# A change to a kernel

A Trainium2 kernel in raw Bass for eight cores. Each change is traced through the code before it is run; then its result is given, and at the end why.

## The reference

~~~python
import numpy as np
import jax
import jax.numpy as jnp
def _softmax(x, axis=-1):
    return jax.nn.softmax(x, axis=axis)
def _gelu(x):
    return jax.nn.gelu(x, approximate=True)
def _silu(x):
    return jax.nn.silu(x)
def _sigmoid(x):
    return jax.nn.sigmoid(x)
def _layernorm(x, axis=-1, eps=1e-05):
    m = jnp.mean(x, axis=axis, keepdims=True)
    v = jnp.var(x, axis=axis, keepdims=True)
    return (x - m) / jnp.sqrt(v + eps)
def _scatter_add(tgt, idx, src, axis=0):
    return tgt.at[idx].add(src)
def _segment_sum(src, seg, n):
    return jax.ops.segment_sum(src, seg, n)
kernel_name = 'mk_adj_resnorm_d1_adj_r2_efff45'
def setup_inputs(seed: int=0):
    np.random.seed(seed)
    _w = jnp.asarray
    def _rec_inputs():
        import jax
        import jax.numpy as jnp
        _gk = jax.random.key(seed)
        x = -0.000929 + 1 * jax.random.normal(jax.random.fold_in(_gk, 1), (8192, 64), jnp.float32)
        _w = (1.0 + jnp.arange(8192, dtype=jnp.float32)) ** (-0.5)
        _w = _w / _w.mean()
        _pij = jnp.clip(0.000488281 * _w[:, None] * _w[None, :], 0.0, 1.0)
        _a = jax.random.uniform(jax.random.fold_in(_gk, 2), (8192, 8192)) < _pij
        _af = _a.astype(jnp.float32)
        adj = _af
        return (x, adj)
    x, adj = _rec_inputs()
    def _L0_gnn_setup():
        import jax, jax.numpy as jnp
        import numpy as np
        N, D_IN, D_OUT = (8192, 64, 64)
        AVG_DEG = 32.0
        L2_EPS = 1e-12
        key = jax.random.key(seed)
        kx, ka, kw, kb = jax.random.split(key, 4)
        X = jax.random.normal(kx, (N, D_IN), dtype=jnp.float32)
        adj = (jax.random.uniform(ka, (N, N)) < AVG_DEG / N).astype(jnp.float32)
        bound = 1.0 / np.sqrt(2 * D_IN)
        W = jax.random.uniform(kw, (2 * D_IN, D_OUT), dtype=jnp.float32, minval=-bound, maxval=bound)
        b = jax.random.uniform(kb, (D_OUT,), dtype=jnp.float32, minval=-bound, maxval=bound)
        return {'X': X, 'adj': adj, 'W': W, 'b': b}
    _L0_gnn_all = _L0_gnn_setup()
    _L0_gnn_in = {k: v for k, v in _L0_gnn_all.items() if k in ('W', 'b')}
    del _L0_gnn_all
    return {'x': x, 'adj': adj, 'L0_gnn_W': _L0_gnn_in['W'], 'L0_gnn_b': _L0_gnn_in['b']}
def reference(x, adj, L0_gnn_W, L0_gnn_b):
    import jax
    import jax.numpy as jnp
    def _L0_gnn_ref(X, adj, W, b):
        import jax, jax.numpy as jnp
        import numpy as np
        N, D_IN, D_OUT = (8192, 64, 64)
        AVG_DEG = 32.0
        L2_EPS = 1e-12
        deg = jnp.clip(jnp.sum(adj, axis=1, keepdims=True) + 1.0, 1.0, None)
        h_neigh = (adj @ X + X) / deg
        concat = jnp.concatenate([X, h_neigh], axis=1)
        z = concat @ W + b
        out = jax.nn.relu(z)
        norm = jnp.linalg.norm(out, axis=1, keepdims=True)
        return out / jnp.maximum(norm, L2_EPS)
    x = _layernorm(x + _L0_gnn_ref(x, adj, L0_gnn_W, L0_gnn_b), axis=-1)
    return x
_drawn_inputs = setup_inputs
def setup_inputs(seed=0):
    import zlib
    import numpy as np
    out = dict(_drawn_inputs(seed))
    spreads = {}
    factors = {'L0_gnn_b': 3.586}
    for name, (base, spread) in spreads.items():
        noise = np.random.default_rng([zlib.crc32(name.encode()), seed]).standard_normal(out[name].shape)
        drawn = base * np.exp(spread * noise) if base else spread * noise
        out[name] = jnp.asarray(drawn.astype(out[name].dtype))
    for name, factor in factors.items():
        out[name] = (out[name] * factor).astype(out[name].dtype)
    return out
~~~

## The kernel

This version passes the check below.

~~~python
from contextlib import ExitStack
import numpy as np
import concourse.bass as bass
from concourse import mybir
CORES = 8
N = 8192
D = 64
P = 128
NB = N // P
OWN = NB // CORES
BANK = 512
L2_EPS = 1e-12
LN_EPS = 1e-5
GROUPS = (4, 3, 1)
STEPS = ((2,) * 32, (2,) * 32, (2, 2) + (4,) * 14 + (2, 2))
LAST = len(GROUPS) - 1
BASE = [sum(GROUPS[:g]) for g in range(len(GROUPS))]
X_PARTS = 8
PART = NB // X_PARTS
SLOTS = 28
SUM_CHUNKS = 2
SUM_STEPS = SUM_CHUNKS * STEPS[0][0]
FOLDS = SUM_STEPS.bit_length() - 1
HALVES = (slice(0, P // 2), slice(P // 2, P))
ADD_OWN_AT = 5
TRANSPOSE_OWN_AT, SELF_PART_AT = 5, 6
TURN_AT = (8, 11, 15, 18, 22, 25, 29, 32)
PRODUCT_AT = (10, 13, 17, 20, 24, 27, 31, 34)
START_LAST_AT = 45
NEIGHBOURS_AT = (None, 3, 1)
DEGREES_AT = (None, 3, 5)
ENDING_AT = 4
assert sum(GROUPS) == OWN and all(sum(s) == NB for s in STEPS) and max(GROUPS) * P <= BANK
assert GROUPS[LAST] == 1 and SLOTS % SUM_CHUNKS == 0 and PART * D <= BANK and OWN <= PART
F32 = mybir.dt.float32
ALU = mybir.AluOpType
ACT = mybir.ActivationFunctionType
class Chunk:
    def __init__(self, index, group, number, first, steps, at):
        self.index, self.group, self.number, self.first, self.steps = index, group, number, first, steps
        self.cols = GROUPS[group] * P
        self.width = steps * self.cols
        self.at = at
        self.slot = index % SLOTS
        self.landing = 16 * (index // SLOTS + 1)
def plan_chunks():
    chunks, at = [], 0
    for g, steps in enumerate(STEPS):
        for number, s in enumerate(steps):
            chunks.append(Chunk(len(chunks), g, number, sum(steps[:number]), s, at))
            at += chunks[-1].width
    return chunks
CHUNKS = plan_chunks()
SLOT_WIDTH = max(c.width for c in CHUNKS)
GROUP_END = [1 + max(c.index for c in CHUNKS if c.group == g) for g in range(len(GROUPS))]
SUMMED = GROUP_END[LAST - 1]
assert len(CHUNKS) - SLOTS <= SUMMED
HIDDEN_STEPS = ("DEG", "Z", "EPS_DEG", "M", "Y", "EPS_M", "STATS", "MOMENTS", "INV_STD", "SHIFT")
LAST_STEPS = ("DEG", "Z", "NORM_SQ", "EPS_DEG", "M", "Y", "EPS_M", "STATS", "MOMENTS", "INV_STD", "OUT")
def step(group, name):
    return group * len(HIDDEN_STEPS) + (LAST_STEPS if group == LAST else HIDDEN_STEPS).index(name) + 1
def gnn_resnorm(nc: bass.Bass, x, adj, params, out):
    with ExitStack() as ctx:
        def sb(name, shape):
            return ctx.enter_context(nc.sbuf_tensor(name, shape, F32))
        def ps(name, shape):
            return ctx.enter_context(nc.psum_tensor(name, shape, F32))
        def sem(name):
            return ctx.enter_context(nc.semaphore(name))
        ring = sb("ring", [P, SLOTS, SLOT_WIDTH])
        x_sb = sb("x_sb", [P, NB, D])
        identity = sb("identity", [P, P])
        ones = sb("ones", [P, 1])
        params_sb = sb("params_sb", [P, 2 * D])
        w_neigh = params_sb[:, 0:D]
        w_self_b = params_sb[0:D + 1, D:2 * D]
        w_neigh_pair = sb("w_neigh_pair", [P, 2 * D])
        sums = [sb(f"sums{g}", [P, SUM_STEPS * n * P]) for g, n in enumerate(GROUPS[:LAST])]
        x_pairs = sb("x_pairs", [P, PART // 2, P])
        xw = sb("xw", [P, NB, D + 1])
        xT = sb("xT", [D + 1, OWN, P])
        hT = [sb(f"hT{g}", [P, n * P]) for g, n in enumerate(GROUPS[:LAST])]
        z_self = sb("z_self", [P, OWN, D])
        deg = sb("deg", [P, OWN])
        eps_deg = sb("eps_deg", [P, OWN])
        z = sb("z", [P, OWN, D])
        relu = sb("relu", [P, OWN, D])
        square = sb("square", [P, OWN, D])
        norm_sq = sb("norm_sq", [P, OWN])
        norm = sb("norm", [P, OWN])
        m = sb("m", [P, OWN])
        eps_m = sb("eps_m", [P, OWN])
        y = sb("y", [P, OWN, D])
        stats = sb("stats", [P, OWN, nc.vector.BN_STATS_DIM])
        moments = sb("moments", [P, OWN, nc.vector.BN_AGGR_DIM])
        std = sb("std", [P, OWN])
        inv_std = sb("inv_std", [P, OWN])
        shift = sb("shift", [P, OWN])
        out_sb = sb("out_sb", [P, OWN, D])
        hT_ps = [ps(f"hT_ps{g}", [P, BANK]) for g in range(LAST)]
        z_self_ps = ps("z_self_ps", [P, OWN, D])
        zn_ps = [ps(f"zn_ps{g}", [P, BANK]) for g in range(LAST)]
        deg_ps = ps("deg_ps", [P, BANK])
        last_ps = ps("last_ps", [P, BANK])
        x_pairs_ps = last_ps
        xw_ps = z_self_ps
        xT_ps = [hT_ps[1][0:D, :], zn_ps[1][0:D, :]]
        x_landed = [sem(f"x_landed{i}") for i in range(X_PARTS)]
        params_landed = sem("params_landed")
        pair_made = sem("pair_made")
        consts_set = sem("consts_set")
        ones_set = sem("ones_set")
        chunk_landed = [sem(f"chunk_landed{s}") for s in range(SLOTS)]
        chunk_multiplied = sem("chunk_multiplied")
        chunk_summed = sem("chunk_summed")
        x_pairs_made = sem("x_pairs_made")
        x_pairs_copied = sem("x_pairs_copied")
        xw_made = sem("xw_made")
        xw_copied = sem("xw_copied")
        xT_made = sem("xT_made")
        xT_copied = sem("xT_copied")
        z_self_made = sem("z_self_made")
        z_self_copied = sem("z_self_copied")
        hT_copied = sem("hT_copied")
        sums_folded = sem("sums_folded")
        deg_made = sem("deg_made")
        zn_made = sem("zn_made")
        tail_step = sem("tail_step")
        relu_made = sem("relu_made")
        norm_sq_made = sem("norm_sq_made")
        norm_made = sem("norm_made")
        std_made = sem("std_made")
        out_made = sem("out_made")
        out_stored = sem("out_stored")
        CONSTS = 5
        OUTS = 2
        def own(g):
            return range(BASE[g], BASE[g] + GROUPS[g])
        def cols(g):
            return slice(BASE[g], BASE[g] + GROUPS[g])
        def zn(g, k):
            if g == LAST:
                return last_ps[:, 0:D]
            return zn_ps[g][:, (k - BASE[g]) * D:(k - BASE[g] + 1) * D]
        block = ctx.enter_context(nc.Block())
        @block.sync
        def _(sp):
            for c in CHUNKS:
                if c.group == 0 and c.first % PART == 0:
                    i = c.first // PART
                    blocks = slice(i * PART, (i + 1) * PART)
                    sp.dma_start(x_sb[:, blocks, :], x[:, blocks, :]).then_inc(x_landed[i], 16)
                if c.index >= SLOTS:
                    sp.wait_ge(chunk_multiplied, c.index - SLOTS + 1)
                    sp.wait_ge(chunk_summed, c.index - SLOTS + 1)
                src = adj[c.at * P:(c.at + c.width) * P].rearrange("(p n) -> p n", p=P)
                sp.dma_start(ring[:, c.slot, 0:c.width], src).then_inc(chunk_landed[c.slot], 16)
            sp.wait_ge(tail_step, step(LAST, "OUT"))
            sp.dma_start(out[:, cols(LAST), :], out_sb[:, cols(LAST), :]).then_inc(out_stored, 16)
            sp.wait_ge(out_stored, 16 * OUTS)
        @block.gpsimd
        def _(pool):
            pool.memset(identity[:, :], 0.0).then_inc(consts_set, 1)
            pool.memset(ones[:, :], 1.0).then_inc(consts_set, 1)
            pool.memset(xw[:, :, D:D + 1], 1.0).then_inc(consts_set, 1)
            pool.memset(w_neigh_pair[:, :], 0.0).then_inc(consts_set, 1)
            pool.wait_ge(consts_set, CONSTS - 1)
            pool.affine_select(out=identity[:, :], in_=identity[:, :], compare_op=ALU.not_equal, fill=1.0,
                               base=0, pattern=[[-1, P]], channel_multiplier=1).then_inc(consts_set, 1)
        @block.scalar
        def _(act):
            act.dma_start(params_sb[:, :], params).then_inc(params_landed, 16)
            act.wait_ge(consts_set, CONSTS)
            act.wait_ge(params_landed, 16)
            for half in HALVES:
                nc.scalar.activation(w_neigh_pair[half, half], w_neigh[half, :], ACT.Copy).then_inc(pair_made, 1)
            act.wait_ge(xT_made, 1)
            for h, half in enumerate(xT_ps):
                blocks = slice(h * OWN // 2, (h + 1) * OWN // 2)
                nc.scalar.activation(xT[0:D, blocks, :], half.rearrange("d (k p) -> d k p", p=P),
                                     ACT.Copy).then_inc(xT_copied, 1)
            act.wait_ge(z_self_made, 1)
            nc.scalar.activation(z_self[:, :, :], z_self_ps[:, :, :], ACT.Copy).then_inc(z_self_copied, 1)
            def copy_xw(part):
                act.wait_ge(x_pairs_made, part + 1)
                if part:
                    act.wait_ge(xw_made, part)
                nc.scalar.activation(x_pairs[:, :, :], x_pairs_ps.rearrange("p (i n) -> p i n", n=P),
                                     ACT.Copy).then_inc(x_pairs_copied, 1)
                act.wait_ge(xw_made, part + 1)
                nc.scalar.activation(xw[:, part * PART:(part + 1) * PART, 0:D], xw_ps[:, :, :],
                                     ACT.Copy).then_inc(xw_copied, 1)
            def copy_hT(g):
                act.wait_ge(chunk_multiplied, GROUP_END[g])
                nc.scalar.activation(hT[g][:, :], hT_ps[g][:, 0:GROUPS[g] * P], ACT.Copy).then_inc(hT_copied, 1)
            def make_relu(g):
                act.wait_ge(tail_step, step(g, "Z"))
                nc.scalar.activation(relu[:, cols(g), :], z[:, cols(g), :], ACT.Relu).then_inc(relu_made, 1)
            def make_norm(g):
                nc.scalar.activation(norm[:, cols(g)], norm_sq[:, cols(g)], ACT.Sqrt).then_inc(norm_made, 1)
            def make_std(g):
                act.wait_ge(tail_step, step(g, "MOMENTS"))
                for k in own(g):
                    last = nc.scalar.activation(std[:, k:k + 1], moments[:, k, 1:2], ACT.Sqrt, bias=eps_m[:, k:k + 1])
                last.then_inc(std_made, 1)
            for part in range(X_PARTS):
                copy_xw(part)
            for g in range(LAST):
                copy_hT(g)
                make_relu(g)
                act.wait_ge(relu_made, g + 1)
                for k in own(g):
                    last = nc.scalar.activation(square[:, k, :], relu[:, k, :], ACT.Square,
                                                accum_out=norm_sq[:, k:k + 1])
                last.then_inc(norm_sq_made, 1)
                act.wait_ge(norm_sq_made, g + 1)
                make_norm(g)
                make_std(g)
                act.wait_ge(tail_step, step(g, "SHIFT"))
                for k in own(g):
                    last = nc.scalar.activation(out_sb[:, k, :], y[:, k, :], ACT.Identity, bias=shift[:, k:k + 1],
                                                scale=inv_std[:, k:k + 1])
                last.then_inc(out_made, 1)
            act.wait_ge(out_made, LAST)
            act.dma_start(out[:, 0:BASE[LAST], :], out_sb[:, 0:BASE[LAST], :]).then_inc(out_stored, 16)
            make_relu(LAST)
            act.wait_ge(tail_step, step(LAST, "NORM_SQ"))
            make_norm(LAST)
            make_std(LAST)
        @block.vector
        def _(dve):
            def add_chunks(c):
                n, part, width = SUM_CHUNKS, sums[c.group], SUM_CHUNKS * c.width
                for i in range(n):
                    dve.wait_ge(chunk_landed[c.slot + i], CHUNKS[c.index + i].landing)
                src = ring[:, c.slot:c.slot + n, 0:c.width]
                if c.number < 2 * n:
                    half, to = width // 2, c.number // n
                    nc.vector.tensor_tensor(part[:, to * half:(to + 1) * half], src[:, 0, :], src[:, 1, :],
                                            ALU.add).then_inc(chunk_summed, n)
                else:
                    dve.wait_ge(chunk_summed, c.index)
                    to = part[:, :].rearrange("p (i c) -> p i c", i=n)
                    nc.vector.tensor_tensor(to, to, src, ALU.add).then_inc(chunk_summed, n)
            def fold_sums(g):
                for f in range(FOLDS):
                    width = (SUM_STEPS >> f + 1) * GROUPS[g] * P
                    if f == 0:
                        dve.wait_ge(chunk_summed, GROUP_END[g])
                    else:
                        dve.wait_ge(sums_folded, g * FOLDS + f)
                    nc.vector.tensor_tensor(sums[g][:, 0:width], sums[g][:, 0:width], sums[g][:, width:2 * width],
                                            ALU.add).then_inc(sums_folded, 1)
            def after(g, name):
                dve.wait_ge(tail_step, step(g, name))
            def take_degree(g):
                if g == LAST:
                    dve.wait_ge(chunk_multiplied, GROUP_END[LAST])
                    nc.vector.tensor_scalar(deg[:, cols(g)], last_ps[:, D:D + 1], 1.0, None,
                                            ALU.max).then_inc(tail_step, 1)
                else:
                    dve.wait_ge(deg_made, g + 1)
                    nc.vector.tensor_scalar(deg[:, cols(g)], deg_ps[:, 0:GROUPS[g]], 1.0, 1.0, ALU.add,
                                            ALU.max).then_inc(tail_step, 1)
            def linear(g):
                if g == 0:
                    dve.wait_ge(z_self_copied, 1)
                after(g, "DEG")
                if g < LAST:
                    dve.wait_ge(zn_made, g + 1)
                for k in own(g):
                    last = nc.vector.scalar_tensor_tensor(out=z[:, k, :], in0=z_self[:, k, :],
                                                          scalar=deg[:, k:k + 1], in1=zn(g, k),
                                                          op0=ALU.mult, op1=ALU.add)
                last.then_inc(tail_step, 1)
                if g == LAST:
                    after(g, "Z")
                    for k in own(g):
                        last = nc.vector.scalar_tensor_tensor(out=square[:, k, :], in0=z[:, k, :], scalar=0.0,
                                                              in1=z[:, k, :], op0=ALU.max, op1=ALU.mult,
                                                              accum_out=norm_sq[:, k:k + 1])
                    last.then_inc(tail_step, 1)
                nc.vector.tensor_scalar(eps_deg[:, cols(g)], deg[:, cols(g)], L2_EPS, None,
                                        ALU.mult).then_inc(tail_step, 1)
            def take_norm(g):
                after(g, "EPS_DEG")
                dve.wait_ge(norm_made, g + 1)
                nc.vector.tensor_tensor(m[:, cols(g)], norm[:, cols(g)], eps_deg[:, cols(g)],
                                        ALU.max).then_inc(tail_step, 1)
            def residual(g):
                dve.wait_ge(relu_made, g + 1)
                after(g, "M")
                for k in own(g):
                    last = nc.vector.scalar_tensor_tensor(out=y[:, k, :], in0=x_sb[:, k, :], scalar=m[:, k:k + 1],
                                                          in1=relu[:, k, :], op0=ALU.mult, op1=ALU.add)
                last.then_inc(tail_step, 1)
                nc.vector.scalar_tensor_tensor(out=eps_m[:, cols(g)], in0=m[:, cols(g)], scalar=LN_EPS,
                                               in1=m[:, cols(g)], op0=ALU.mult,
                                               op1=ALU.mult).then_inc(tail_step, 1)
            def take_stats(g):
                after(g, "Y")
                for k in own(g):
                    last = nc.vector.bn_stats(stats[:, k, :], y[:, k, :])
                last.then_inc(tail_step, 1)
            def take_moments(g):
                after(g, "STATS")
                for k in own(g):
                    last = nc.vector.bn_aggr(moments[:, k, :], stats[:, k, :])
                last.then_inc(tail_step, 1)
            def invert_std(g):
                dve.wait_ge(std_made, g + 1)
                nc.vector.reciprocal(inv_std[:, cols(g)], std[:, cols(g)]).then_inc(tail_step, 1)
            def normalise(g):
                after(g, "INV_STD")
                if g == LAST:
                    for k in own(g):
                        last = nc.vector.tensor_scalar(out_sb[:, k, :], y[:, k, :], moments[:, k, 0:1],
                                                       inv_std[:, k:k + 1], ALU.subtract, ALU.mult)
                    last.then_inc(tail_step, 1)
                else:
                    nc.vector.scalar_tensor_tensor(out=shift[:, cols(g)], in0=moments[:, cols(g), 0],
                                                   scalar=-1.0, in1=inv_std[:, cols(g)], op0=ALU.mult,
                                                   op1=ALU.mult).then_inc(tail_step, 1)
            ending = (take_degree, linear, take_norm, residual, take_stats, take_moments, invert_std, normalise)
            nc.vector.memset(xT[D:D + 1, :, :], 1.0).then_inc(ones_set, 1)
            for c in CHUNKS[0:SUMMED:SUM_CHUNKS]:
                add_chunks(c)
                if c.number + SUM_CHUNKS == len(STEPS[c.group]):
                    fold_sums(c.group)
                at = (c.number - ENDING_AT) // SUM_CHUNKS
                if c.group and 0 <= at < len(ending):
                    ending[at](c.group - 1)
            for g in (LAST - 1, LAST):
                for stage in ending:
                    stage(g)
        @block.tensor
        def _(pe):
            def multiply(c):
                g = c.group
                for s in range(c.steps):
                    half, j = s % 2, c.first + s
                    last = nc.tensor.matmul(hT_ps[g][half * D:(half + 1) * D, 0:c.cols], x_sb[:, j, :],
                                            ring[:, c.slot, s * c.cols:(s + 1) * c.cols],
                                            start=(j < 2), stop=False, skip_group_check=True)
                last.then_inc(chunk_multiplied, 1)
            def multiply_last(c):
                for s in range(c.steps):
                    j = c.first + s
                    for nodes in HALVES:
                        at = s * c.cols + nodes.start
                        last = nc.tensor.matmul(last_ps[nodes, 0:D + 1], ring[:, c.slot, at:at + P // 2], xw[:, j, :],
                                                start=False, stop=(j == NB - 1), skip_group_check=True)
                last.then_inc(chunk_multiplied, 1)
            def start_last():
                pe.wait_ge(xw_copied, X_PARTS)
                nc.tensor.matmul(last_ps[:, 0:D + 1], identity[:, :], xw[:, BASE[LAST], :], start=True, stop=False,
                                 skip_group_check=True)
            def turn_x(part):
                if part:
                    pe.wait_ge(x_pairs_copied, part)
                for i in range(PART // 2):
                    j = part * PART + 2 * i
                    last = nc.tensor.matmul(x_pairs_ps[:, i * P:(i + 1) * P],
                                            x_sb[:, j:j + 2, :].rearrange("p j d -> p (j d)"), identity[:, :],
                                            start=(i == 0), stop=True, skip_group_check=True)
                last.then_inc(x_pairs_made, 1)
            def make_xw(part):
                pe.wait_ge(x_pairs_copied, part + 1)
                if part:
                    pe.wait_ge(xw_copied, part)
                else:
                    pe.wait_ge(z_self_copied, 1)
                    pe.wait_ge(pair_made, len(HALVES))
                for i in range(PART // 2):
                    last = nc.tensor.matmul(xw_ps[:, 2 * i:2 * i + 2, :].rearrange("p j d -> p (j d)"),
                                            x_pairs[:, i, :], w_neigh_pair[:, :], start=(i == 0), stop=True,
                                            skip_group_check=True)
                last.then_inc(xw_made, 1)
            def add_own(g):
                for k in own(g):
                    at = (k - BASE[g]) * P
                    nc.tensor.matmul(hT_ps[g][0:D, at:at + P], x_sb[:, k, :], identity[:, :],
                                     start=False, stop=False, skip_group_check=True)
            def transpose_own():
                for k in range(OWN):
                    h, at = divmod(k, OWN // 2)
                    last = nc.tensor.matmul(xT_ps[h][:, at * P:(at + 1) * P], x_sb[:, k, :], identity[:, :],
                                            start=True, stop=True)
                last.then_inc(xT_made, 1)
            def self_part():
                pe.wait_ge(params_landed, 16)
                pe.wait_ge(ones_set, 1)
                pe.wait_ge(xT_copied, len(xT_ps))
                for k in range(OWN):
                    last = nc.tensor.matmul(z_self_ps[:, k, :], xT[:, k, :], w_self_b, start=(k == 0), stop=True,
                                            skip_group_check=True)
                last.then_inc(z_self_made, 1)
            def neighbour_part(g):
                pe.wait_ge(hT_copied, g + 1)
                for k in own(g):
                    for nodes in HALVES:
                        at = (k - BASE[g]) * P + nodes.start
                        last = nc.tensor.matmul(zn(g, k)[nodes, :], hT[g][:, at:at + P // 2], w_neigh,
                                                start=(k == BASE[g]), stop=True, skip_group_check=True)
                last.then_inc(zn_made, 1)
            def degrees(g):
                if g:
                    pe.wait_ge(tail_step, step(g - 1, "DEG"))
                pe.wait_ge(sums_folded, (g + 1) * FOLDS)
                for k in range(GROUPS[g]):
                    for nodes in HALVES:
                        at = k * P + nodes.start
                        last = nc.tensor.matmul(deg_ps[nodes, k:k + 1], sums[g][:, at:at + P // 2], ones[:, :],
                                                start=(k == 0), stop=True, skip_group_check=True)
                last.then_inc(deg_made, 1)
            def between(c):
                g = c.group
                if g < LAST and c.number == ADD_OWN_AT:
                    add_own(g)
                if c.index == TRANSPOSE_OWN_AT:
                    transpose_own()
                if c.index == SELF_PART_AT:
                    self_part()
                if c.number == NEIGHBOURS_AT[g]:
                    neighbour_part(g - 1)
                if c.number == DEGREES_AT[g]:
                    degrees(g - 1)
                if c.index in TURN_AT:
                    turn_x(TURN_AT.index(c.index))
                if c.index in PRODUCT_AT:
                    make_xw(PRODUCT_AT.index(c.index))
                if c.index == START_LAST_AT:
                    start_last()
            pe.wait_ge(consts_set, CONSTS)
            for c in CHUNKS:
                if c.group == 0 and c.first % PART == 0:
                    pe.wait_ge(x_landed[c.first // PART], 16)
                if c.group == 1 and c.number == 0:
                    pe.wait_ge(xT_copied, len(xT_ps))
                pe.wait_ge(chunk_landed[c.slot], c.landing)
                if c.group < LAST:
                    multiply(c)
                else:
                    multiply_last(c)
                between(c)
def build_program():
    nc = bass.Bass("TRN2", target_bir_lowering=False)
    x = nc.dram_tensor("x", [P, NB, D], F32, kind="ExternalInput").ap()
    adj = nc.dram_tensor("adj", [OWN * P * N], F32, kind="ExternalInput").ap()
    params = nc.dram_tensor("params", [P, 2 * D], F32, kind="ExternalInput").ap()
    out = nc.dram_tensor("out", [P, OWN, D], F32, kind="ExternalOutput").ap()
    gnn_resnorm(nc, x, adj, params, out)
    return nc
def kernel(x, adj, L0_gnn_W, L0_gnn_b):
    from concourse.bass_utils import run_bass_kernel_spmd
    x, adj, w, b = (np.asarray(a) for a in (x, adj, L0_gnn_W, L0_gnn_b))
    params = np.zeros((P, 2 * D), w.dtype)
    params[0:D, 0:D] = params[D:2 * D, 0:D] = w[D:2 * D]
    params[0:D, D:2 * D], params[D, D:2 * D] = w[0:D], b
    in_maps = []
    for core in range(CORES):
        first = core * OWN * P
        x_core = np.roll(x, -first, axis=0).reshape(NB, P, D).transpose(1, 0, 2)
        rows = np.roll(adj[first:first + OWN * P], -first, axis=1).reshape(OWN, P, NB, P)
        flat = []
        for c in CHUNKS:
            part = rows[BASE[c.group]:BASE[c.group] + GROUPS[c.group], :, c.first:c.first + c.steps]
            flat.append(part.transpose(3, 2, 0, 1).reshape(-1))
        in_maps.append({"x": np.ascontiguousarray(x_core), "adj": np.concatenate(flat), "params": params})
    r = run_bass_kernel_spmd(build_program(), in_maps, core_ids=list(range(CORES)))
    return np.concatenate([r.results[core]["out"].transpose(1, 0, 2).reshape(OWN * P, D) for core in range(CORES)])
~~~

## The check

Each version is built for the chip and then run in the instruction-level simulator with its race detector on. The run must end, and the outputs must be finite and agree with the reference within bounds. A version can fail by a data race, a semaphore race, a deadlock, NaN or inf, wrong values, a read of memory that it has not written, or a refusal by the build. The simulator fills memory that was never written with NaN and refuses most reads of bytes that still belong to an earlier tile. The race detector takes semaphore waits and drains, with what follows from them, as order. Queue order serves between TensorE's matmuls and transposes, except in the row-tile case below; on another engine it does not order a compute instruction's write after an earlier compute instruction's read, whatever the distance. It also counts as data races, when nothing orders them, two engines on one PSUM bank and 32-partition quadrant, reads included; two matmuls from different row tiles of one tiling mode into one bank and quadrant; and two Pool instructions in which different Q7 cores both read or both write the same 16 partitions, the cores being counted from each operand's start partition. A wait on an engine's compute instruction covers its earlier compute instructions. Most reads of SBUF or PSUM bytes last written under another tensor's name are refused, padding included.

## Change 1, to the kernel above

~~~diff
--- before.py
+++ after.py
@@ -12,26 +12,25 @@
 L2_EPS = 1e-12
 LN_EPS = 1e-5
 GROUPS = (4, 3, 1)
-STEPS = ((2,) * 32, (2,) * 32, (2, 2) + (4,) * 14 + (2, 2))
+STEPS = ((4,) * 16, (4,) * 16, (2, 2) + (4,) * 14 + (2, 2))
 LAST = len(GROUPS) - 1
 BASE = [sum(GROUPS[:g]) for g in range(len(GROUPS))]
 X_PARTS = 8
 PART = NB // X_PARTS
-SLOTS = 28
-SUM_CHUNKS = 2
-SUM_STEPS = SUM_CHUNKS * STEPS[0][0]
+SLOTS = 14
+SUM_STEPS = STEPS[0][0]
 FOLDS = SUM_STEPS.bit_length() - 1
 HALVES = (slice(0, P // 2), slice(P // 2, P))
-ADD_OWN_AT = 5
-TRANSPOSE_OWN_AT, SELF_PART_AT = 5, 6
-TURN_AT = (8, 11, 15, 18, 22, 25, 29, 32)
-PRODUCT_AT = (10, 13, 17, 20, 24, 27, 31, 34)
-START_LAST_AT = 45
-NEIGHBOURS_AT = (None, 3, 1)
-DEGREES_AT = (None, 3, 5)
+ADD_OWN_AT = 2
+TRANSPOSE_OWN_AT, SELF_PART_AT = 2, 3
+TURN_AT = (4, 5, 7, 9, 11, 12, 14, 16)
+PRODUCT_AT = (5, 6, 8, 10, 12, 13, 15, 17)
+START_LAST_AT = 23
+NEIGHBOURS_AT = (None, 2, 1)
+DEGREES_AT = (None, 2, 5)
 ENDING_AT = 4
 assert sum(GROUPS) == OWN and all(sum(s) == NB for s in STEPS) and max(GROUPS) * P <= BANK
-assert GROUPS[LAST] == 1 and SLOTS % SUM_CHUNKS == 0 and PART * D <= BANK and OWN <= PART
+assert GROUPS[LAST] == 1 and PART * D <= BANK and OWN <= PART
 F32 = mybir.dt.float32
 ALU = mybir.AluOpType
 ACT = mybir.ActivationFunctionType
@@ -54,7 +53,6 @@
 SLOT_WIDTH = max(c.width for c in CHUNKS)
 GROUP_END = [1 + max(c.index for c in CHUNKS if c.group == g) for g in range(len(GROUPS))]
 SUMMED = GROUP_END[LAST - 1]
-assert len(CHUNKS) - SLOTS <= SUMMED
 HIDDEN_STEPS = ("DEG", "Z", "EPS_DEG", "M", "Y", "EPS_M", "STATS", "MOMENTS", "INV_STD", "SHIFT")
 LAST_STEPS = ("DEG", "Z", "NORM_SQ", "EPS_DEG", "M", "Y", "EPS_M", "STATS", "MOMENTS", "INV_STD", "OUT")
 def step(group, name):
@@ -152,7 +150,7 @@
                     sp.dma_start(x_sb[:, blocks, :], x[:, blocks, :]).then_inc(x_landed[i], 16)
                 if c.index >= SLOTS:
                     sp.wait_ge(chunk_multiplied, c.index - SLOTS + 1)
-                    sp.wait_ge(chunk_summed, c.index - SLOTS + 1)
+                    sp.wait_ge(chunk_summed, min(c.index - SLOTS + 1, SUMMED))
                 src = adj[c.at * P:(c.at + c.width) * P].rearrange("(p n) -> p n", p=P)
                 sp.dma_start(ring[:, c.slot, 0:c.width], src).then_inc(chunk_landed[c.slot], 16)
             sp.wait_ge(tail_step, step(LAST, "OUT"))
@@ -229,19 +227,16 @@
             make_std(LAST)
         @block.vector
         def _(dve):
-            def add_chunks(c):
-                n, part, width = SUM_CHUNKS, sums[c.group], SUM_CHUNKS * c.width
-                for i in range(n):
-                    dve.wait_ge(chunk_landed[c.slot + i], CHUNKS[c.index + i].landing)
-                src = ring[:, c.slot:c.slot + n, 0:c.width]
-                if c.number < 2 * n:
-                    half, to = width // 2, c.number // n
-                    nc.vector.tensor_tensor(part[:, to * half:(to + 1) * half], src[:, 0, :], src[:, 1, :],
-                                            ALU.add).then_inc(chunk_summed, n)
+            def add_chunk(c):
+                part, half = sums[c.group], c.width // 2
+                dve.wait_ge(chunk_landed[c.slot], c.landing)
+                src = ring[:, c.slot, 0:c.width]
+                if c.number < 2:
+                    to = part[:, c.number * half:(c.number + 1) * half]
+                    nc.vector.tensor_tensor(to, src[:, 0:half], src[:, half:c.width], ALU.add).then_inc(chunk_summed, 1)
                 else:
                     dve.wait_ge(chunk_summed, c.index)
-                    to = part[:, :].rearrange("p (i c) -> p i c", i=n)
-                    nc.vector.tensor_tensor(to, to, src, ALU.add).then_inc(chunk_summed, n)
+                    nc.vector.tensor_tensor(part[:, :], part[:, :], src, ALU.add).then_inc(chunk_summed, 1)
             def fold_sums(g):
                 for f in range(FOLDS):
                     width = (SUM_STEPS >> f + 1) * GROUPS[g] * P
@@ -323,11 +318,11 @@
                                                    op1=ALU.mult).then_inc(tail_step, 1)
             ending = (take_degree, linear, take_norm, residual, take_stats, take_moments, invert_std, normalise)
             nc.vector.memset(xT[D:D + 1, :, :], 1.0).then_inc(ones_set, 1)
-            for c in CHUNKS[0:SUMMED:SUM_CHUNKS]:
-                add_chunks(c)
-                if c.number + SUM_CHUNKS == len(STEPS[c.group]):
+            for c in CHUNKS[0:SUMMED]:
+                add_chunk(c)
+                if c.number + 1 == len(STEPS[c.group]):
                     fold_sums(c.group)
-                at = (c.number - ENDING_AT) // SUM_CHUNKS
+                at = c.number - ENDING_AT
                 if c.group and 0 <= at < len(ending):
                     ending[at](c.group - 1)
             for g in (LAST - 1, LAST):
~~~

### Trace

1. The hunks, in order.
 - Constants: `STEPS` for groups 0 and 1 becomes `(4,) * 16`; `SLOTS` goes from 28 to 14; `SUM_CHUNKS` is removed; `SUM_STEPS = STEPS[0][0]`; all the `*_AT` positions except `ENDING_AT` and some unchanged entries move.
 - Asserts: the `SLOTS % SUM_CHUNKS` term and `len(CHUNKS) - SLOTS <= SUMMED` go.
 - Sync: the wait on `chunk_summed` is capped with `min(..., SUMMED)`.
 - Vector: `add_chunks` becomes `add_chunk`, one chunk at a time, incrementing `chunk_summed` by 1; it touches `ring` and `sums`.
 - Vector loop: stride 1, fold at `c.number + 1`, stage index `c.number - ENDING_AT`.

2. Shapes. Group 0 has 16 chunks of width 4*512 = 2048, group 1 has 16 of 4*384 = 1536, and group 2 has 18 of 256 or 512. `GROUP_END` is [16, 32, 50] and `SUMMED` is 32. `SLOT_WIDTH` is 2048, so the ring takes 14*2048*4 = 114688 bytes per partition, against 28*1024*4 = 114688 before. `SUM_STEPS` is 4, as 2*2 was, and `FOLDS` is 3 - 1 = 2. The sums keep their sizes, 2048 and 1536 floats. No space grows. No printed line still uses `SUM_CHUNKS`.

3. Is every ring slot free when it is refilled? Chunk 14 takes slot 0 and waits for multiplied >= 1 and summed >= 1. Chunk 31 takes slot 3 after both counters reach 18, so chunk 17 is finished. Chunk 45 waits for 32 on both, and chunk 31 was the last summed one. Chunk 46 takes slot 4 from chunk 32, waiting for multiplied >= 33 and summed >= min(33, 32) = 32. Chunk 32 belongs to group 2, which Vector never reads, so the matmul wait alone frees it. Chunk 49 waits for multiplied 36 and summed 32. The removed assert guarded the uncapped form; `min` now covers it, since the counter ends at 32.

4. Can two loads share a `chunk_landed` count? Each slot has its own semaphore. Chunk 14's load starts after TensorE and Vector have both finished chunk 0, each having waited for landing 16. The next landing is 32. For chunk 46 the landing is 16*4 = 64, after chunk 32 was consumed at 48. The Trainium skill's page on DMA asks for one semaphore per in-flight slot, and this has it.

5. Sum operands. Chunk 0: `half` = 1024, output `part[:, 0:1024]`, inputs steps 0,1 and steps 2,3. Chunk 1 fills 1024:2048. Chunk 2 adds all 2048 columns in place, layout step*512 + column on both sides. For group 1, `half` is 768, filling 0:768 and 768:1536. All bytes are written before the first read. Inputs are SBUF and fp32 starting at partition 0, legal for `tensor_tensor`.

6. Does anything order chunk 2's read of `sums0`? `dve.wait_ge(chunk_summed, c.index)` waits for 2, both initial writes. Chunk 3 waits for 3, chunk 15 for 15, chunk 18 for 18, chunk 31 for 31. Each chunk adds exactly 1. Chunks 16 and 17 write `sums1`, untouched earlier, so their lack of a wait is harmless. The fold waits for 16 or 32, then for `sums_folded` 1 or 3. Fold widths are 2*cols and 1*cols, ending with one block per node column, as `degrees` reads.

7. Does the new step width break the PSUM accumulation? `half = s % 2` with `c.first` a multiple of 4 equals j % 2. In chunk 0, j = 0 starts partitions 0:64 and j = 1 starts 64:128, which are different quadrants. Later steps, 2 to 63, accumulate. `add_own` at number 2 adds after both starts and before the copy's wait for 16 or 32. The PSUM page of the Trainium skill puts a start's clearing at the bank times the written quadrants, so neither half clears the other.

8. Is x present for each moved read? Part p is waited for at chunk 2p. The turns at (4,5,7,9,11,12,14,16) need chunks (0,2,4,6,8,10,12,14), all earlier. `transpose_own` at chunk 2 reads blocks 0 to 7, all part 0; `self_part` at 3 waits for `xT_copied` 2, parameters and ones. Group 1 first writes `hT_ps[1]` at chunk 16 after its own `xT_copied` wait.

9. Turn and product now meet at chunks 5 and 12. Could this deadlock or overwrite? At 5, `turn_x(1)` runs first and waits for `x_pairs_copied` >= 1. ScalarE supplies it after turn 0 at chunk 4, having passed `xT_made` at 2 and `z_self_made` at 3. Then `make_xw(0)` reads `x_pairs`. ScalarE's next overwrite of `x_pairs` waits for `xw_made` >= 1. At 12, `turn_x(5)` needs copied 5; ScalarE's part 4 needs `x_pairs_made` 5 from chunk 11 and `xw_made` 4 from chunk 10. Then `make_xw(4)` waits for copied 5 and `xw_copied` 4. The bank `last_ps` is rewritten only after its copy, and `z_self_ps` only after `z_self_copied` or `xw_copied`. The cycle does not arise.

10. The tail end. Turn 7 is at 16 and product 7 at 17. Neighbours of group 0 come at chunk 18, waiting for `hT_copied`, which ScalarE reaches after `copy_xw(7)`; product 7 is already issued. `degrees(0)` also at 18 needs `sums_folded` 2, made by Vector after chunk 15. `start_last` at 23 waits for `xw_copied` 8, so `last_ps` has no remaining reader of pairs, and group 2 starts at 32.

11. Vector stages for group 0 follow chunks 20 to 27. `take_degree` at 20 needs `deg_made` 1 from TensorE at 18, which needs neither chunk 19 nor later sums. `linear` at 21 needs `zn_made` 1, also from 18; the others need ScalarE only. All eight stages fit, since numbers 4 to 11 are below 16, and `tail_step` keeps its sequence.

12. Group 1: neighbours at chunk 33 need ScalarE past group 0 and multiplied 32. `degrees(1)` at 37 waits for `tail_step` 1 and `sums_folded` 4, made after chunk 31. Loading chunk 31 needs multiplied 18, already behind TensorE at that point; loading chunk 37 needs 24 on both counters. No circular wait. `deg_ps` is rewritten only after the group 0 degree read.

13. The host slices use the same `CHUNKS`, so `at`, `first` and the packed adj agree; total columns remain 8*64*128.

14. Weighing: the riskiest new access is the reuse of slots 4 to 7 by chunks 46 to 49, closed by `sp.wait_ge(chunk_multiplied, c.index - SLOTS + 1)`. The crowded turn and product positions close by their own waits. No fault remains, and the forecast is a pass.

Verdict before the run: it passes the check (chance of passing: 95 in 100).

### Result

The version passed the check. It also gave the right result on a Trainium2 chip.

## Why change 1 passed

A near version deadlocked:

~~~text
DeadlockException: Deadlock detected!
simulate(): machine quiescent with 5 timeline(s) still parked — deadlock:
  Core 0: ACT waits for PE, PE waits for ACT.
  Core 0: ACT is stuck at I-238 (EventSemaphore, just before kernel.py:189): xw_made (Sem130) is 7 and must be >= 8. PE I-696 (Matmult, kernel.py:370) would add 1, but comes 14 instructions after I-682, where PE is stuck.
  Core 0: PE is stuck at I-682 (EventSemaphore, just before kernel.py:398): hT_copied (Sem136) is 0 and must be >= 1. ACT I-241 (Activation, kernel.py:193) would add 1, but comes 3 instructions after I-238, where ACT is stuck; 1 more instruction would add to it.
[cut]
~~~

From that version to this one:

~~~diff
--- before.py
+++ after.py
@@ -27,5 +27,5 @@
 PRODUCT_AT = (5, 6, 8, 10, 12, 13, 15, 17)
 START_LAST_AT = 23
-NEIGHBOURS_AT = (None, 1, 1)
+NEIGHBOURS_AT = (None, 2, 1)
 DEGREES_AT = (None, 2, 5)
 ENDING_AT = 4
~~~

The tightest place is where `copy_hT(0)` stands on ScalarE. It is queued behind all eight `copy_xw` calls, and the last of these waits for `xw_made` 8. TensorE gives that count in `make_xw(7)`, placed at index 17 by `PRODUCT_AT`.

`neighbour_part(0)` waits for `hT_copied` 1. With `NEIGHBOURS_AT = (None, 2, 1)` it comes at group 1's number 2, index 16 + 2 = 18, so `make_xw(7)` has already been issued.

The near version had `(None, 1, 1)`, which gives index 17. Inside `between`, `neighbour_part` stands before `make_xw`. PE stopped at I-682 with `hT_copied` 0, and ACT at I-238 with `xw_made` 7. The missing increment, I-696, lay 14 instructions on: eight neighbour matmuls, two waits and four product matmuls, which matches the code.

The rule comes from the code and the message: each engine meets its waits in program order, so an increment queued behind a wait that depends on it never arrives. The message counts five parked timelines and its printed part names only two. By the code, Sync and Vector are held as followers: with TensorE stopped after chunk 17, Sync cannot pass its wait for multiplied 19 before loading chunk 32, and Vector cannot pass `take_degree(0)`, whose `deg_made` comes from `degrees(0)` at index 18.

The trace in hindsight. The forecast was right. Step 10 decided it: neighbours at 18, product 7 at 17, "product 7 is already issued". It reached the real ordering, although step 14 named the reuse of slots 4 to 7 as the riskiest place. One statement is false. Step 11 says "the others need ScalarE only": `take_stats`, `take_moments` and `normalise` wait only on Vector's own `tail_step`, while `take_norm` and `residual` wait on both it and a ScalarE count. The conclusion there stands. The remaining counts agree on recounting, among them the ring at 114688 bytes, landings 48 and 64, and chunk 49 waiting for 36 and 32. The pass settles the doubts on slot reuse and on the meetings at 5 and 12 for the checker, and the chip run gave the right result.

To carry over. When chunks are made larger and positions in an engine's queue are renumbered, convert each per-group number to a global index and check, also within one index, that every increment another engine needs is issued before the wait that depends on that engine's later work.
